# A change to a kernel

A Trainium2 kernel in Tile for eight cores. Each change is traced through the code before it is run; then its result is given, and at the end why.

## The kernel

This version passes the check below.

~~~python
from contextlib import ExitStack
import concourse.bass as bass
import concourse.tile as tile
from concourse import mybir
from concourse.libnrt import (
    PhysicalAddress,
    get_dma_mask_from_physical,
    logical_to_physical_core_id,
)
from concourse.masks import make_identity
AF = mybir.ActivationFunctionType
ALU = mybir.AluOpType
ET = mybir.EngineType
BF = mybir.dt.bfloat16
F32 = mybir.dt.float32
NB = 4
EPS = 1e-5
SCALE = 1.0 / (32.0**0.5)
P = "L0_xattn_"
def input_shard_spec():
    return {
        "x": (("core_a", "core_b", "hbm"), None, None),
        "ctx_1024": (("core_a", "core_b", "hbm"), None, None),
    }
class Jobs:
    def __init__(self):
        self.items = []
    def add(self, release, due, cost, fn):
        self.items.append([release, due, len(self.items), cost, fn])
    def take(self, now, budget):
        while True:
            ready = [i for i in self.items if i[0] <= now]
            if not ready:
                return max(budget, 0.0) if budget > 0 else budget
            best = min(ready, key=lambda i: (i[1], i[2]))
            if budget <= 0 and best[1] > now:
                return budget
            self.items.remove(best)
            best[4]()
            budget -= best[3]
def kernel(tc, ins, outs):
    nc = tc.nc
    x, ctx, out = ins["x"], ins["ctx_1024"], outs[0]
    flat = lambda t: t.flatten().rearrange("(p f) -> p f", p=128)
    recv_d = nc.dram_tensor("recv_d", [3, 7, 128, 2048], BF)
    with (
        tc.sbuf_pool(name="const", bufs=1) as cp,
        tc.sbuf_pool(name="work", bufs=1) as wp,
        tc.psum_pool(name="psum", bufs=1) as pp,
        tc.manual_schedule(engines={ET.PE, ET.Activation, ET.DVE, ET.Pool, ET.SP}),
        ExitStack() as stack,
    ):
        xs = [cp.tile([128, 4, 512], BF, name=f"x{b}") for b in range(NB)]
        cs = [cp.tile([128, 4, 512], BF, name=f"c{b}") for b in range(NB)]
        W = {n: cp.tile([128, 4, 512], BF, name=n) for n in ("Wq", "Wk", "Wv", "Wo")}
        gb_raw = cp.tile([128, 4, 4], BF, name="gb_raw")
        gb = cp.tile([128, 4, 4], F32, name="gb")
        bo = cp.tile([128, 512], BF, name="bo")
        one0 = cp.tile([128, 128], BF, name="one0")
        ident = cp.tile([128, 128], BF, name="ident")
        neghalf = cp.tile([128, 4], F32, name="neghalf")
        recv = cp.tile([128, 7, 2048], BF, name="recv")
        rs = cp.tile([128, NB, 64], F32, name="rs")
        def load_tok(dst, src):
            nc.sync.dma_start(
                out=dst[:].rearrange("p n d -> p (n d)"), in_=flat(src)
            )
        def load_w(n):
            nc.sync.dma_start(
                out=W[n][:], in_=ins[P + n][:, :].rearrange("(d p) h -> p d h", p=128)
            )
        load_tok(cs[0], ctx[0])
        load_tok(xs[0], x[0])
        load_w("Wk")
        for k, n in enumerate(("q_norm_g", "q_norm_b", "kv_norm_g", "kv_norm_b")):
            nc.gpsimd.dma_start(
                out=gb_raw[:, k, :].unsqueeze(2),
                in_=ins[P + n][:].rearrange("(d p) -> p d", p=128).unsqueeze(2),
            )
        load_w("Wq")
        load_w("Wv")
        load_w("Wo")
        nc.vector.memset(bo[:], 0.0)
        nc.vector.memset(one0[:], 0.0)
        nc.vector.memset(one0[0:1, :], 1.0)
        nc.vector.memset(neghalf[:], -0.5)
        nc.sync.dma_start(out=bo[0:1, :], in_=ins[P + "bo"][:].unsqueeze(0))
        for b in range(1, NB):
            load_tok(cs[b], ctx[b])
            load_tok(xs[b], x[b])
        make_identity(nc, ident[:])
        tc_cc = stack.enter_context(
            tc.collective(
                replica_groups=[list(range(8))], shared_outs=[recv_d[:], recv[:]], sems=NB
            )
        )
        def misc(shape, dt=F32):
            return pp.tile(shape, dt, name="misc", tag="misc", bufs=4)
        QT, KT, VA, XT, CT, CTX, CTT, Y = {}, {}, {}, {}, {}, {}, {}, {}
        mv, rstd, nmr, xn = {}, {}, {}, {}
        def ln_stats(b, which, n):
            src = (xs if which == "x" else cs)[b]
            key = (b, which)
            if n == 0:
                mv[key] = wp.tile([128, 4, 2], F32, name="mv", tag="mv", bufs=4)
            st = wp.tile([128, 6], F32, name="st", tag="st", bufs=4)
            nc.vector.bn_stats(st[:], src[:, n, :])
            nc.vector.bn_aggr(mv[key][:, n, :], st[:])
        def ln_rstd(b, which):
            key = (b, which)
            ve = wp.tile([128, 4], F32, name="ve", tag="ve", bufs=4)
            rstd[key] = wp.tile([128, 4], F32, name="rstd", tag="rstd", bufs=4)
            nmr[key] = wp.tile([128, 4], F32, name="nmr", tag="nmr", bufs=4)
            nc.gpsimd.tensor_scalar(
                ve[:], mv[key][:, :, 1], EPS, 0.0, op0=ALU.add, op1=ALU.add
            )
            nc.gpsimd.tensor_tensor(rstd[key][:], ve[:], neghalf[:], op=ALU.pow)
            nc.gpsimd.tensor_scalar(
                ve[:], mv[key][:, :, 0], -1.0, 0.0, op0=ALU.mult, op1=ALU.add
            )
            nc.gpsimd.tensor_tensor(nmr[key][:], ve[:], rstd[key][:], op=ALU.mult)
            xn[key] = wp.tile([128, 4, 512], BF, name="xn", tag="xn" + which, bufs=1)
        def ln_norm(b, which, n, eng):
            key = (b, which)
            src = (xs if which == "x" else cs)[b]
            eng.tensor_scalar(
                xn[key][:, n, :],
                src[:, n, :],
                rstd[key][:, n : n + 1],
                nmr[key][:, n : n + 1],
                op0=ALU.mult,
                op1=ALU.add,
            )
        def job_xt(b, which, d2, act=False):
            T = XT if which == "x" else CT
            if d2 == 0:
                T[b] = wp.tile([128, 4, 512], BF, name="T" + which, tag="T" + which, bufs=1)
            ps = misc([128, 2, 512], BF)
            for j in range(2):
                d = d2 * 2 + j
                for n in range(4):
                    nc.tensor.transpose(
                        ps[:, j, n * 128 : n * 128 + 128],
                        xn[(b, which)][:, n, d * 128 : d * 128 + 128],
                        ident[:],
                    )
            k = 0 if which == "x" else 2
            for j in range(2):
                d = d2 * 2 + j
                g1, b1 = gb[:, k, d : d + 1], gb[:, k + 1, d : d + 1]
                if act and j == 1:
                    nc.scalar.activation(T[b][:, d, :], ps[:, j, :], AF.Identity, bias=b1, scale=g1)
                else:
                    nc.vector.tensor_scalar(T[b][:, d, :], ps[:, j, :], g1, b1, op0=ALU.mult, op1=ALU.add)
        def evac(dst, src, act=False):
            if act:
                nc.scalar.copy(dst, src)
            else:
                nc.vector.tensor_copy(dst, src)
        def job_qk(b, which, m, act=False):
            T, w, D = (XT, "Wq", QT) if which == "q" else (CT, "Wk", KT)
            D[(b, m)] = wp.tile([128, 512], BF, name=which + "T", tag=which + "T", bufs=6)
            ps = misc([128, 512])
            for d in range(4):
                nc.tensor.matmul(
                    ps[:], W[w][:, d, m * 128 : m * 128 + 128], T[b][:, d, :],
                    start=(d == 0), stop=(d == 3),
                )
            evac(D[(b, m)][:], ps[:], act)
        def job_v(b, c, act=False):
            if c == 0:
                VA[b] = wp.tile([128, 4, 16, 33], BF, name="VA", tag="VA", bufs=2)
                nc.gpsimd.memset(VA[b][:, :, :, 32:33], 1.0)
            ps = misc([128, 512])
            for d in range(4):
                nc.tensor.matmul(
                    ps[:], CT[b][:, d, c * 128 : c * 128 + 128], W["Wv"][:, d, :],
                    start=(d == 0), stop=(d == 3),
                )
            evac(VA[b][:, c, :, 0:32], ps[:].rearrange("p (h e) -> p h e", h=16), act)
        avps = {}
        def job_av(b, m, n2, half):
            if half == 0:
                avps[(b, m, n2)] = misc([128, 2, 4, 33])
            ps = avps[(b, m, n2)]
            n = n2 * 2 + half
            for hl in range(4):
                for c in range(4):
                    nc.tensor.matmul(
                        ps[:, half, hl, :],
                        PT[(b, m)][:, c, hl, n * 128 : n * 128 + 128],
                        VA[b][:, c, m * 4 + hl, :],
                        start=(c == 0), stop=(c == 3),
                    )
            if half == 1:
                if m == 0 and n2 == 0:
                    CTX[b] = wp.tile([128, 4, 512], BF, name="ctxo", tag="ctxo", bufs=1)
                r = rs[:, b, m * 16 + n2 * 8 : m * 16 + n2 * 8 + 8]
                nc.vector.reciprocal(r.rearrange("p (n h) -> p n h", n=2), ps[:, :, :, 32])
                nc.vector.tensor_tensor(
                    CTX[b][:, n2 * 2 : n2 * 2 + 2, m * 128 : m * 128 + 128].rearrange(
                        "p n (h e) -> p n h e", h=4
                    ),
                    ps[:, :, :, 0:32],
                    r.rearrange("p (n h) -> p n h", n=2).unsqueeze(3).to_broadcast([128, 2, 4, 32]),
                    op=ALU.mult,
                )
        def job_ct(b, m):
            if m == 0:
                CTT[b] = wp.tile([128, 4, 512], BF, name="ctt", tag="ctt", bufs=3)
            ps = misc([128, 512], BF)
            for n in range(4):
                nc.tensor.transpose(
                    ps[:, n * 128 : n * 128 + 128],
                    CTX[b][:, n, m * 128 : m * 128 + 128],
                    ident[:],
                )
            evac(CTT[b][:, m, :], ps[:])
        def job_wo(b, n):
            if n == 0:
                Y[b] = wp.tile([128, 4, 512], BF, name="y", tag="y", bufs=2)
            ps = misc([128, 512])
            for m in range(4):
                nc.tensor.matmul(
                    ps[:], CTT[b][:, m, n * 128 : n * 128 + 128], W["Wo"][:, m, :],
                    start=(m == 0), stop=False,
                )
            nc.tensor.matmul(ps[:], one0[:], bo[:], start=False, stop=True)
            ge = wp.tile([128, 512], F32, name="ge", tag="ge", bufs=3)
            nc.scalar.activation(ge[:], ps[:], AF.Gelu)
            nc.gpsimd.tensor_tensor(Y[b][:, n, :], ge[:], xs[b][:, n, :], op=ALU.add)
        cc = tc_cc
        def send(b):
            dst_t = recv if b == NB - 1 else recv_d
            for arm in tc.SwitchCoreId([ET.Pool, ET.SP], n=256):
                rank = arm.logical % 8
                if rank == 0:
                    total = 0
                    for r in range(1, 8):
                        ph = logical_to_physical_core_id(arm.logical + r, arm.node_id_4)
                        m = get_dma_mask_from_physical(ph, int(arm) % 128)
                        total += bin(m).count("1")
                    if b == 0:
                        cc.wait_entry_barrier(synchronizes=[recv_d[:], recv[:]])
                    nc.sync.dma_start(
                        out=flat(out[b]), in_=Y[b][:].rearrange("p n d -> p (n d)")
                    )
                    cc.wait_inc(cc.sems[b], total, acquire=[dst_t[:]])
                    for r in range(1, 8):
                        src = dst_t[:, r - 1, :] if b == NB - 1 else dst_t[b, r - 1]
                        nc.sync.dma_start(out=flat(out[4 * r + b]), in_=src)
                else:
                    me = int(arm) % 128
                    tgt = logical_to_physical_core_id(
                        arm.logical - arm.logical % 8, arm.node_id_4
                    )
                    pa = PhysicalAddress.from_phys(tgt, node_id=arm.node_id_4)
                    dst = dst_t[:, rank - 1, :] if b == NB - 1 else dst_t[b, rank - 1]
                    cc.remote_dma(
                        dst,
                        Y[b][:].rearrange("p n d -> p (n d)"),
                        remote_sem=cc.sems[b],
                        pid=pa.pnc,
                        routing_id=pa.rid,
                        dma_engine_mask=get_dma_mask_from_physical(me, tgt),
                    )
        for n in range(4):
            ln_stats(0, "c", n)
        ln_rstd(0, "c")
        for n in range(4):
            ln_stats(0, "x", n)
        nc.vector.tensor_copy(gb[:], gb_raw[:])
        for n in range(4):
            ln_norm(0, "c", n, nc.vector if n % 2 == 0 else nc.gpsimd)
        ln_rstd(0, "x")
        for n in range(4):
            ln_norm(0, "x", n, nc.vector if n % 2 == 0 else nc.gpsimd)
        for d2 in range(2):
            job_xt(0, "c", d2, act=True)
        job_qk(0, "k", 0, act=True)
        for d2 in range(2):
            job_xt(0, "x", d2, act=True)
        job_qk(0, "q", 0, act=True)
        jobs = Jobs()
        STEPS = 32 * NB
        PT = {}
        sps = {}
        def scores(t):
            b, s = divmod(t, 32)
            m, r = divmod(s, 8)
            c, pr = divmod(r, 2)
            ps = pp.tile([128, 2, 512], F32, name="S", tag="S", bufs=2)
            for j in range(2):
                hl = pr * 2 + j
                nc.tensor.matmul(
                    ps[:, j, :],
                    KT[(b, m)][hl * 32 : hl * 32 + 32, c * 128 : c * 128 + 128],
                    QT[(b, m)][hl * 32 : hl * 32 + 32, :],
                    start=True, stop=True,
                )
            sps[t] = ps
        def expo(t):
            b, s = divmod(t, 32)
            m, r = divmod(s, 8)
            c, pr = divmod(r, 2)
            if r == 0:
                PT[(b, m)] = wp.tile([128, 4, 4, 512], BF, name="PT", tag="PT", bufs=2)
            nc.scalar.activation(
                PT[(b, m)][:, c, pr * 2 : pr * 2 + 2, :], sps[t][:], AF.Exp, scale=SCALE
            )
        for b in range(NB):
            t0 = 32 * b
            if b > 0:
                for d2 in range(2):
                    jobs.add(t0 - 21, t0 - 14, 0.45, lambda b=b, d2=d2: job_xt(b, "c", d2))
                for d2 in range(2):
                    jobs.add(t0 - 17, t0 - 10, 0.45, lambda b=b, d2=d2: job_xt(b, "x", d2))
            for m in range(4):
                if b > 0 or m > 0:
                    jobs.add(t0 - 12, t0 + 8 * m - 4, 0.87, lambda b=b, m=m: job_qk(b, "k", m))
                    jobs.add(t0 - 12, t0 + 8 * m - 3, 0.87, lambda b=b, m=m: job_qk(b, "q", m))
            for c in range(4):
                jobs.add(t0 - 8, t0 + 3 + c, 0.87, lambda b=b, c=c: job_v(b, c))
            for m in range(4):
                e = t0 + 8 * m + 9
                for n2 in range(2):
                    for half in range(2):
                        k = n2 * 2 + half
                        jobs.add(e, e + 1 + k, 0.45, lambda b=b, m=m, n2=n2, half=half: job_av(b, m, n2, half))
                jobs.add(e + 5, e + 6, 0.22, lambda b=b, m=m: job_ct(b, m))
        gelu_at = {0: 76, 1: 76, 2: 108, 3: 999}
        budget = 0.0
        scores(0)
        for t in range(STEPS):
            b, s = divmod(t, 32)
            expo(t)
            if t + 1 < STEPS:
                scores(t + 1)
            if b + 1 < NB:
                if s < 4:
                    ln_stats(b + 1, "c", s)
                elif s < 8:
                    ln_stats(b + 1, "x", s - 4)
                if s == 4:
                    ln_rstd(b + 1, "c")
                if s == 8:
                    ln_rstd(b + 1, "x")
                if 5 <= s < 9:
                    ln_norm(b + 1, "c", s - 5, nc.gpsimd)
                if 9 <= s < 13:
                    ln_norm(b + 1, "x", s - 9, nc.gpsimd)
            budget = jobs.take(t, budget + 0.72)
            for bb in range(NB):
                if gelu_at[bb] == t:
                    for n in range(4):
                        job_wo(bb, n)
                    send(bb)
        jobs.take(10**6, 10**6)
        for n in range(4):
            job_wo(NB - 1, n)
        send(NB - 1)
~~~

## The check

Each version is built for the chip and then run in the instruction-level simulator with its race detector on. The run must end, and the outputs must be finite and agree with the reference within bounds. A version can fail by a data race, a semaphore race, a deadlock, NaN or inf, wrong values, a read of memory that it has not written, or a refusal by the build. The simulator fills memory that was never written with NaN and refuses most reads of bytes that still belong to an earlier tile. Tile gives a tile its slot at its first write; tiles of one tag take their slots in the order in which the code first writes them, while other ready work may be reordered; a deadlock over slots is found when the kernel is built.

## Change 1, to the kernel above

~~~diff
--- before.py
+++ after.py
@@ -56,7 +56,6 @@
         gb_raw = cp.tile([128, 4, 4], BF, name="gb_raw")
         gb = cp.tile([128, 4, 4], F32, name="gb")
         bo = cp.tile([128, 512], BF, name="bo")
-        one0 = cp.tile([128, 128], BF, name="one0")
         ident = cp.tile([128, 128], BF, name="ident")
         neghalf = cp.tile([128, 4], F32, name="neghalf")
         recv = cp.tile([128, 7, 2048], BF, name="recv")
@@ -69,33 +68,38 @@
             nc.sync.dma_start(
                 out=W[n][:], in_=ins[P + n][:, :].rearrange("(d p) h -> p d h", p=128)
             )
-        load_tok(cs[0], ctx[0])
-        load_tok(xs[0], x[0])
-        load_w("Wk")
         for k, n in enumerate(("q_norm_g", "q_norm_b", "kv_norm_g", "kv_norm_b")):
-            nc.gpsimd.dma_start(
+            nc.scalar.dma_start(
                 out=gb_raw[:, k, :].unsqueeze(2),
                 in_=ins[P + n][:].rearrange("(d p) -> p d", p=128).unsqueeze(2),
             )
+        for n in range(4):
+            nc.sync.dma_start(
+                out=xs[0][:, n, :], in_=x[0].rearrange("(p n) d -> p n d", n=4)[:, n, :]
+            )
+        for n in range(4):
+            nc.sync.dma_start(
+                out=cs[0][:, n, :], in_=ctx[0].rearrange("(p n) d -> p n d", n=4)[:, n, :]
+            )
         load_w("Wq")
+        load_w("Wk")
         load_w("Wv")
+        load_tok(cs[1], ctx[1])
+        load_tok(xs[1], x[1])
         load_w("Wo")
-        nc.vector.memset(bo[:], 0.0)
-        nc.vector.memset(one0[:], 0.0)
-        nc.vector.memset(one0[0:1, :], 1.0)
-        nc.vector.memset(neghalf[:], -0.5)
-        nc.sync.dma_start(out=bo[0:1, :], in_=ins[P + "bo"][:].unsqueeze(0))
-        for b in range(1, NB):
+        nc.sync.dma_start(out=bo[:], in_=ins[P + "bo"][:].unsqueeze(0).to_broadcast([128, 512]))
+        for b in range(2, NB):
             load_tok(cs[b], ctx[b])
             load_tok(xs[b], x[b])
+        nc.vector.memset(neghalf[:], -0.5)
         make_identity(nc, ident[:])
         tc_cc = stack.enter_context(
             tc.collective(
-                replica_groups=[list(range(8))], shared_outs=[recv_d[:], recv[:]], sems=NB
+                replica_groups=[list(range(8))], shared_outs=[recv_d[:], recv[:]], sems=NB + 1
             )
         )
         def misc(shape, dt=F32):
-            return pp.tile(shape, dt, name="misc", tag="misc", bufs=4)
+            return pp.tile(shape, dt, name="misc", tag="misc", bufs=2)
         QT, KT, VA, XT, CT, CTX, CTT, Y = {}, {}, {}, {}, {}, {}, {}, {}
         mv, rstd, nmr, xn = {}, {}, {}, {}
         def ln_stats(b, which, n):
@@ -106,31 +110,41 @@
             st = wp.tile([128, 6], F32, name="st", tag="st", bufs=4)
             nc.vector.bn_stats(st[:], src[:, n, :])
             nc.vector.bn_aggr(mv[key][:, n, :], st[:])
-        def ln_rstd(b, which):
+        def ln_rstd(b, which, lo=0, hi=4):
             key = (b, which)
+            if lo == 0:
+                rstd[key] = wp.tile([128, 4], F32, name="rstd", tag="rstd", bufs=4)
+                xn[key] = wp.tile([128, 4, 512], BF, name="xn", tag="xn" + which, bufs=1)
             ve = wp.tile([128, 4], F32, name="ve", tag="ve", bufs=4)
-            rstd[key] = wp.tile([128, 4], F32, name="rstd", tag="rstd", bufs=4)
+            nc.vector.tensor_scalar(
+                ve[:, lo:hi], mv[key][:, lo:hi, 1], EPS, None, op0=ALU.add
+            )
+            nc.gpsimd.tensor_tensor(
+                rstd[key][:, lo:hi], ve[:, lo:hi], neghalf[:, lo:hi], op=ALU.pow
+            )
+        def ln_shift(b, which):
+            key = (b, which)
+            t = wp.tile([128, 4], F32, name="nm", tag="nm", bufs=4)
             nmr[key] = wp.tile([128, 4], F32, name="nmr", tag="nmr", bufs=4)
             nc.gpsimd.tensor_scalar(
-                ve[:], mv[key][:, :, 1], EPS, 0.0, op0=ALU.add, op1=ALU.add
-            )
-            nc.gpsimd.tensor_tensor(rstd[key][:], ve[:], neghalf[:], op=ALU.pow)
-            nc.gpsimd.tensor_scalar(
-                ve[:], mv[key][:, :, 0], -1.0, 0.0, op0=ALU.mult, op1=ALU.add
-            )
-            nc.gpsimd.tensor_tensor(nmr[key][:], ve[:], rstd[key][:], op=ALU.mult)
-            xn[key] = wp.tile([128, 4, 512], BF, name="xn", tag="xn" + which, bufs=1)
-        def ln_norm(b, which, n, eng):
+                t[:], mv[key][:, :, 0], -1.0, 0.0, op0=ALU.mult, op1=ALU.add
+            )
+            nc.gpsimd.tensor_tensor(nmr[key][:], t[:], rstd[key][:], op=ALU.mult)
+        def ln_norm(b, which, n, pool=True):
             key = (b, which)
             src = (xs if which == "x" else cs)[b]
-            eng.tensor_scalar(
-                xn[key][:, n, :],
-                src[:, n, :],
-                rstd[key][:, n : n + 1],
-                nmr[key][:, n : n + 1],
-                op0=ALU.mult,
-                op1=ALU.add,
-            )
+            if pool:
+                nc.gpsimd.tensor_scalar(
+                    xn[key][:, n, :], src[:, n, :],
+                    rstd[key][:, n : n + 1], nmr[key][:, n : n + 1],
+                    op0=ALU.mult, op1=ALU.add,
+                )
+            else:
+                nc.vector.tensor_scalar(
+                    xn[key][:, n, :], src[:, n, :],
+                    mv[key][:, n, 0:1], rstd[key][:, n : n + 1],
+                    op0=ALU.subtract, op1=ALU.mult,
+                )
         def job_xt(b, which, d2, act=False):
             T = XT if which == "x" else CT
             if d2 == 0:
@@ -216,22 +230,35 @@
                     ident[:],
                 )
             evac(CTT[b][:, m, :], ps[:])
+        H, G = {}, {}
+        projected = set()
         def job_wo(b, n):
             if n == 0:
-                Y[b] = wp.tile([128, 4, 512], BF, name="y", tag="y", bufs=2)
+                H[b] = wp.tile([128, 4, 512], BF, name="h", tag="h", bufs=2)
             ps = misc([128, 512])
             for m in range(4):
                 nc.tensor.matmul(
                     ps[:], CTT[b][:, m, n * 128 : n * 128 + 128], W["Wo"][:, m, :],
-                    start=(m == 0), stop=False,
-                )
-            nc.tensor.matmul(ps[:], one0[:], bo[:], start=False, stop=True)
-            ge = wp.tile([128, 512], F32, name="ge", tag="ge", bufs=3)
-            nc.scalar.activation(ge[:], ps[:], AF.Gelu)
-            nc.gpsimd.tensor_tensor(Y[b][:, n, :], ge[:], xs[b][:, n, :], op=ALU.add)
+                    start=(m == 0), stop=(m == 3),
+                )
+            nc.vector.tensor_tensor(H[b][:, n, :], ps[:], bo[:], op=ALU.add)
+            if n == 3:
+                projected.add(b)
+        def gelu(b, lo=0, hi=4, eng=None):
+            if lo == 0:
+                G[b] = wp.tile([128, 4, 512], BF, name="ge", tag="ge", bufs=2)
+                Y[b] = wp.tile([128, 4, 512], BF, name="y", tag="y", bufs=2)
+            nc.scalar.activation(G[b][:, lo:hi, :], H[b][:, lo:hi, :], AF.Gelu)
+            (eng or nc.gpsimd).tensor_tensor(
+                Y[b][:, lo:hi, :], G[b][:, lo:hi, :], xs[b][:, lo:hi, :], op=ALU.add
+            )
         cc = tc_cc
-        def send(b):
-            dst_t = recv if b == NB - 1 else recv_d
+        first_send = [True]
+        def send(b, piece=0, lo=0, hi=4):
+            last = b == NB - 1
+            dst_t = recv if last else recv_d
+            sem = cc.sems[b + piece]
+            L, R = lo * 512, hi * 512
             for arm in tc.SwitchCoreId([ET.Pool, ET.SP], n=256):
                 rank = arm.logical % 8
                 if rank == 0:
@@ -240,122 +267,174 @@
                         ph = logical_to_physical_core_id(arm.logical + r, arm.node_id_4)
                         m = get_dma_mask_from_physical(ph, int(arm) % 128)
                         total += bin(m).count("1")
-                    if b == 0:
+                    if first_send[0]:
                         cc.wait_entry_barrier(synchronizes=[recv_d[:], recv[:]])
                     nc.sync.dma_start(
-                        out=flat(out[b]), in_=Y[b][:].rearrange("p n d -> p (n d)")
-                    )
-                    cc.wait_inc(cc.sems[b], total, acquire=[dst_t[:]])
-                    for r in range(1, 8):
-                        src = dst_t[:, r - 1, :] if b == NB - 1 else dst_t[b, r - 1]
-                        nc.sync.dma_start(out=flat(out[4 * r + b]), in_=src)
+                        out=flat(out[b])[:, L:R],
+                        in_=Y[b][:].rearrange("p n d -> p (n d)")[:, L:R],
+                    )
+                    cc.wait_inc(
+                        sem, total, acquire=[recv[:, :, L:R] if last else recv_d[b]]
+                    )
+                    if last:
+                        for r in range(1, 8):
+                            nc.sync.dma_start(
+                                out=flat(out[4 * r + b])[:, L:R], in_=recv[:, r - 1, L:R]
+                            )
+                    else:
+                        for r in range(1, 8):
+                            nc.sync.dma_start(out=flat(out[4 * r + b]), in_=recv_d[b, r - 1])
                 else:
                     me = int(arm) % 128
                     tgt = logical_to_physical_core_id(
                         arm.logical - arm.logical % 8, arm.node_id_4
                     )
                     pa = PhysicalAddress.from_phys(tgt, node_id=arm.node_id_4)
-                    dst = dst_t[:, rank - 1, :] if b == NB - 1 else dst_t[b, rank - 1]
+                    dst = recv[:, rank - 1, L:R] if last else recv_d[b, rank - 1]
                     cc.remote_dma(
                         dst,
-                        Y[b][:].rearrange("p n d -> p (n d)"),
-                        remote_sem=cc.sems[b],
+                        Y[b][:].rearrange("p n d -> p (n d)")[:, L:R],
+                        remote_sem=sem,
                         pid=pa.pnc,
                         routing_id=pa.rid,
                         dma_engine_mask=get_dma_mask_from_physical(me, tgt),
                     )
+            first_send[0] = False
+        def tail():
+            b = NB - 1
+            H[b] = wp.tile([128, 4, 512], BF, name="h", tag="h", bufs=2)
+            acc = {}
+            for n2 in range(2):
+                acc[n2] = pp.tile([128, 2, 512], F32, name="S", tag="S", bufs=3)
+                for j in range(2):
+                    n = n2 * 2 + j
+                    for m in range(3):
+                        nc.tensor.matmul(
+                            acc[n2][:, j, :], CTT[b][:, m, n * 128 : n * 128 + 128],
+                            W["Wo"][:, m, :], start=(m == 0), stop=False,
+                        )
+            warm = wp.tile([128, 1], F32, name="warm", tag="warm", bufs=1)
+            nc.scalar.activation(warm[:], neghalf[:, 0:1], AF.Gelu)
+            for n2 in range(2):
+                for half in range(2):
+                    job_av(b, 3, n2, half)
+            for n2 in range(2):
+                ps = misc([128, 2, 128], BF)
+                for j in range(2):
+                    n = n2 * 2 + j
+                    nc.tensor.transpose(
+                        ps[:, j, :], CTX[b][:, n, 384:512], ident[:]
+                    )
+                evac(CTT[b][:, 3, n2 * 256 : n2 * 256 + 256], ps[:].rearrange("p j q -> p (j q)"))
+                for j in range(2):
+                    n = n2 * 2 + j
+                    nc.tensor.matmul(
+                        acc[n2][:, j, :], CTT[b][:, 3, n * 128 : n * 128 + 128],
+                        W["Wo"][:, 3, :], start=False, stop=True,
+                    )
+                for j in range(2):
+                    n = n2 * 2 + j
+                    nc.vector.tensor_tensor(H[b][:, n, :], acc[n2][:, j, :], bo[:], op=ALU.add)
+                    gelu(b, n, n + 1, nc.vector)
+                send(b, n2, n2 * 2, n2 * 2 + 2)
+        nc.vector.tensor_copy(gb[:], gb_raw[:])
+        for n in range(4):
+            ln_stats(0, "x", n)
+            if n % 2 == 1:
+                ln_rstd(0, "x", n - 1, n + 1)
         for n in range(4):
             ln_stats(0, "c", n)
-        ln_rstd(0, "c")
+            ln_norm(0, "x", n, pool=False)
+            if n % 2 == 1:
+                ln_rstd(0, "c", n - 1, n + 1)
+        for d2 in range(2):
+            job_xt(0, "x", d2, act=True)
         for n in range(4):
-            ln_stats(0, "x", n)
-        nc.vector.tensor_copy(gb[:], gb_raw[:])
-        for n in range(4):
-            ln_norm(0, "c", n, nc.vector if n % 2 == 0 else nc.gpsimd)
-        ln_rstd(0, "x")
-        for n in range(4):
-            ln_norm(0, "x", n, nc.vector if n % 2 == 0 else nc.gpsimd)
+            ln_norm(0, "c", n, pool=False)
+        job_qk(0, "q", 0, act=True)
         for d2 in range(2):
             job_xt(0, "c", d2, act=True)
         job_qk(0, "k", 0, act=True)
-        for d2 in range(2):
-            job_xt(0, "x", d2, act=True)
-        job_qk(0, "q", 0, act=True)
         jobs = Jobs()
-        STEPS = 32 * NB
+        GR = 16 * NB
         PT = {}
         sps = {}
-        def scores(t):
-            b, s = divmod(t, 32)
-            m, r = divmod(s, 8)
-            c, pr = divmod(r, 2)
-            ps = pp.tile([128, 2, 512], F32, name="S", tag="S", bufs=2)
-            for j in range(2):
-                hl = pr * 2 + j
-                nc.tensor.matmul(
-                    ps[:, j, :],
-                    KT[(b, m)][hl * 32 : hl * 32 + 32, c * 128 : c * 128 + 128],
-                    QT[(b, m)][hl * 32 : hl * 32 + 32, :],
-                    start=True, stop=True,
-                )
-            sps[t] = ps
-        def expo(t):
-            b, s = divmod(t, 32)
-            m, r = divmod(s, 8)
-            c, pr = divmod(r, 2)
-            if r == 0:
+        def scores(g):
+            b, s = divmod(g, 16)
+            m, c = divmod(s, 4)
+            for pr in range(2):
+                ps = pp.tile([128, 2, 512], F32, name="S", tag="S", bufs=3)
+                sps[(g, pr)] = ps
+                for j in range(2):
+                    hl = pr * 2 + j
+                    nc.tensor.matmul(
+                        ps[:, j, :],
+                        KT[(b, m)][hl * 32 : hl * 32 + 32, c * 128 : c * 128 + 128],
+                        QT[(b, m)][hl * 32 : hl * 32 + 32, :],
+                        start=True, stop=True,
+                    )
+        def expo(g):
+            b, s = divmod(g, 16)
+            m, c = divmod(s, 4)
+            if c == 0:
                 PT[(b, m)] = wp.tile([128, 4, 4, 512], BF, name="PT", tag="PT", bufs=2)
-            nc.scalar.activation(
-                PT[(b, m)][:, c, pr * 2 : pr * 2 + 2, :], sps[t][:], AF.Exp, scale=SCALE
-            )
+            for pr in range(2):
+                nc.scalar.activation(
+                    PT[(b, m)][:, c, pr * 2 : pr * 2 + 2, :], sps[(g, pr)][:], AF.Exp, scale=SCALE
+                )
         for b in range(NB):
-            t0 = 32 * b
+            g0 = 16 * b
             if b > 0:
                 for d2 in range(2):
-                    jobs.add(t0 - 21, t0 - 14, 0.45, lambda b=b, d2=d2: job_xt(b, "c", d2))
+                    jobs.add(g0 - 11, g0 - 7, 0.53, lambda b=b, d2=d2: job_xt(b, "c", d2))
                 for d2 in range(2):
-                    jobs.add(t0 - 17, t0 - 10, 0.45, lambda b=b, d2=d2: job_xt(b, "x", d2))
+                    jobs.add(g0 - 9, g0 - 5, 0.53, lambda b=b, d2=d2: job_xt(b, "x", d2))
             for m in range(4):
                 if b > 0 or m > 0:
-                    jobs.add(t0 - 12, t0 + 8 * m - 4, 0.87, lambda b=b, m=m: job_qk(b, "k", m))
-                    jobs.add(t0 - 12, t0 + 8 * m - 3, 0.87, lambda b=b, m=m: job_qk(b, "q", m))
+                    jobs.add(g0 - 8, g0 + 4 * m - 3, 1.06, lambda b=b, m=m: job_qk(b, "k", m))
+                    jobs.add(g0 - 6, g0 + 4 * m - 2, 1.06, lambda b=b, m=m: job_qk(b, "q", m))
             for c in range(4):
-                jobs.add(t0 - 8, t0 + 3 + c, 0.87, lambda b=b, c=c: job_v(b, c))
+                jobs.add(g0 - 6, g0 + 1 + c, 1.06, lambda b=b, c=c: job_v(b, c))
             for m in range(4):
-                e = t0 + 8 * m + 9
+                if b == NB - 1 and m == 3:
+                    continue
+                e = g0 + 4 * m + 5
                 for n2 in range(2):
                     for half in range(2):
-                        k = n2 * 2 + half
-                        jobs.add(e, e + 1 + k, 0.45, lambda b=b, m=m, n2=n2, half=half: job_av(b, m, n2, half))
-                jobs.add(e + 5, e + 6, 0.22, lambda b=b, m=m: job_ct(b, m))
-        gelu_at = {0: 76, 1: 76, 2: 108, 3: 999}
+                        jobs.add(e, e + n2 * 2 + half, 0.41,
+                                 lambda b=b, m=m, n2=n2, half=half: job_av(b, m, n2, half))
+                jobs.add(e + 4, e + 4, 0.27, lambda b=b, m=m: job_ct(b, m))
+            if b < NB - 1:
+                for n in range(4):
+                    jobs.add(g0 + 22, g0 + 23 + n, 1.06, lambda b=b, n=n: job_wo(b, n))
+        gelus = [(0, 1), (2,)]
         budget = 0.0
         scores(0)
-        for t in range(STEPS):
-            b, s = divmod(t, 32)
-            expo(t)
-            if t + 1 < STEPS:
-                scores(t + 1)
+        for g in range(GR):
+            b, s = divmod(g, 16)
+            expo(g)
             if b + 1 < NB:
                 if s < 4:
                     ln_stats(b + 1, "c", s)
+                    if s == 3:
+                        ln_rstd(b + 1, "c")
+                        ln_shift(b + 1, "c")
+                        for n in range(4):
+                            ln_norm(b + 1, "c", n)
                 elif s < 8:
                     ln_stats(b + 1, "x", s - 4)
-                if s == 4:
-                    ln_rstd(b + 1, "c")
-                if s == 8:
-                    ln_rstd(b + 1, "x")
-                if 5 <= s < 9:
-                    ln_norm(b + 1, "c", s - 5, nc.gpsimd)
-                if 9 <= s < 13:
-                    ln_norm(b + 1, "x", s - 9, nc.gpsimd)
-            budget = jobs.take(t, budget + 0.72)
-            for bb in range(NB):
-                if gelu_at[bb] == t:
-                    for n in range(4):
-                        job_wo(bb, n)
+                    if s == 7:
+                        ln_rstd(b + 1, "x")
+                        ln_shift(b + 1, "x")
+                        for n in range(4):
+                            ln_norm(b + 1, "x", n)
+            budget = jobs.take(g, budget + 1.6)
+            if gelus and projected.issuperset(gelus[0]):
+                for bb in gelus.pop(0):
+                    gelu(bb)
                     send(bb)
+                budget = jobs.take(g, budget + 3.0)
+            if g + 1 < GR:
+                scores(g + 1)
         jobs.take(10**6, 10**6)
-        for n in range(4):
-            job_wo(NB - 1, n)
-        send(NB - 1)
+        tail()
~~~

### Trace

1. Hunks in order.
 - `one0` removed; `bo` filled by a broadcast DMA over 128 partitions.
 - Norm parameters load on `nc.scalar`; `xs[0]` and `cs[0]` load in four slices each; `Wq` now precedes `Wk`.
 - `sems=NB + 1`; PSUM tag `misc` 4→2, tag `S` 2→3.
 - `ln_rstd` takes halves and `ln_shift` is split off; `ln_norm` gains a VectorE form with subtract then mult.
 - `job_wo` writes `H` through a bias add; `gelu` writes `G` and `Y`.
 - `send` gains pieces, with `cc.sems[b + piece]` and slices of `recv`; the barrier follows `first_send`.
 - `tail` is new; the step loop goes by groups of two S tiles, and `scores(g + 1)` moves to the end of the step.

2. PSUM space. An S tile is `[128, 2, 512]` F32, 4096 bytes, two banks; three take 6 banks. A `misc` tile is at most 2 KiB: `[128, 512]` F32 is 2048, `[128, 2, 512]` BF is 2048, and `[128, 2, 4, 33]` F32 is 1056. Two take 2 banks. The sum is 8 of 8 banks.

3. Can two `misc` slots deadlock? `job_av` half 0 opens a tile and half 1 closes it. Jobs due between them may take the other slot. Each other job allocates one tile, fills it and evacuates it itself, so one free slot suffices. Could two `avps` tiles be open together? For one m the due values are e, e+1, e+2, e+3, so (n2=0, half 1) comes before (n2=1, half 0). The next m has e+4, hence later dues. Only one stays open, and `tail` runs its halves in sequence.

4. S slots. `scores(0)` takes A and B. In step g, `expo(g)` reads both; `scores(g+1)` takes C, then A, after the step's jobs. Every writer needs only an earlier exp to finish. In `tail`, `acc[0]` and `acc[1]` take two of three slots after `expo(63)`; nothing else needs S then. No cycle appears.

5. Are K and Q ready when `scores(g+1)` is traced? For b=0, m=1 the k due is 1 and q due is 2; scores(4) is traced at the end of g=3, after `take(3)`. `take` runs due jobs regardless of budget when `best[1] <= now`, so both are done. For b=1, m=0, g0=16: k due 13, q due 14, scores(16) traced at the end of g=15. For m=3: dues 25 and 26, needed at the end of 27. These close by the due rule.

6. Transposes before projections, b=1: job_xt "c" due 9, "x" due 11; release 5 and 7. Norm of c is traced at s=3 and of x at s=7, before `take` of that step. Can job_qk k (release 8, due 13) run before xt c (due 9)? No, the least due goes first. Job q releases at 10 with due 14, after xt x with due 11. Job_v releases at 10 with due 17, after xt c.

7. Reuse of `Tx`, `Tc`, bufs=1. XT[1] is first written at g=7 or later. Old XT[0] readers are job_qk(0, q, m), last due 10 for m=3 (g0+4·3−2). job_xt(1,"x") due 11 follows in due order, but releases at 7; least due goes first, so q due 10, released long before, goes first. CT[0]: k m=3 due 9, inserted before job_xt(1,"c") of due 9; the tie goes to `i[2]`, the insertion number, and b=0 is lower. job_v(0, c) dues 1..4. No late reader of the old tile.

8. `qT`/`kT`, bufs=6. At b=1, m=0..3 are written from step 8 on. Live: K(0,2), K(0,3) and K(1,0..3) make six. K(1,2) displaces K(0,0), and K(1,3) displaces K(0,1), whose scores are traced by the end of step 6. K(1,2) can run no earlier than 8. Q likewise. Next K(2,0), at g≥24, displaces K(1,2), which serves groups 24 to 27. Scores(27) is traced at step 26. Is that a deadlock? The count: writes are in order 1,0;1,1;…; K(2,0) is the ninth index 8, displacing index 2 = K(0,2). K(1,2) is index 6, displaced by index 12, K(3,0), at step 40 or later. Fine.

9. `PT`, bufs=2. PT(b,m+2) is first written by `expo(4(m+2))`, at e+3 for e=4m+5. job_av of m has dues e to e+3. Half 3 of m=0 is due at 8 while `expo(8)` is traced at the start of g=8, before `take(8)`. So PT(0,2) may be first written in code before the last av read of PT(0,0). Is it a deadlock? The jobs release at e=5 with budget. `expo(8)` waits on ScalarE for the release of PT(0,0), which needs job_av half 3, traced later on TensorE. TensorE ahead of it holds `scores(8)` (end of step 7), needing an S slot freed by `expo(7)`: earlier ScalarE work. Then av matmuls need VA and PT(0,0), and `misc` slots evacuated by VectorE. In job_av nothing waits on ScalarE beyond that point: with act false, evacuations are VectorE. So a late reader is not a cycle by queues, provided that a reader traced after the new tile's first write is accepted. Whether it occurs must be counted.

10. Budget count, 1.6 a step; take loops while budget>0. g=0: released jobs (b=0) are k/q for m=1..3, v 0..3: ten at 1.06. Order: k1(1), v0(1), q1(2), v1(2), v2(3), v3(4), k2(5), q2(6), k3(9), q3(10). g=0: 1.6 → k1 .54, v0 −.52. g=1: 1.08 → q1 .02, v1 −1.04. g=2: .56 → v2 −.5. g=3: 1.1 → v3 .04, k2 −1.02. g=4: .58 → q2 −.48. g=5: 1.12; av00(5) .71, av01(6) .30, av(7) −.11. g=6: 1.49 → av(8) 1.08; k3(9) .02, xt c(9) −.51. So m=0 finishes at step 6, before `expo(8)`.

11. m=1: e=9, released at 9, dues 9 to 12; `expo(12)` is traced at g=12 before take(12). g=7: 1.09 → xt c .56, q3 −.5. g=8: 1.1 → xt x(11) .57, xt x .04, k(1,0)(13) −1.02. Job_ct(0,0), e+4=9, releases at 9. g=9: .58 → ct(due 9) or av(9): av has earlier insertion? m=0's ct was inserted earlier: ct .31, av −.1, and av due 9 is the one run. g=10: 1.5 → av 1.09, av .68, av .27 (dues 10–12), then k or q −.79. Finished by 10. Competing early dues are few.

12. Later batches: m=2 e=13, `expo(16)`; m=3 e=17, `expo(20)`. g=11: .81 → q(1,0)(14) −.25, with k(1,0) already run. g=12: 1.35 → next least due: k(1,1)(17)… .29, v/q −.77. g=13: .83 → ct(0,1) .56, av .15, av −.26. g=14: 1.34 → av, av .52, next −.54. Done. m=3 at 17: g=15, 16 spend on v and q; g=17 starts near 1: ct(17) and av's, g=18 the rest. The last av is due 20, run by 18 since the dues 17..20 precede most others. Competing due ≤19 are v's (17–20) and k(1,1), q(1,1), partly run; two steps of 1.6 plus 19 give 4.8 for 1.64 of av plus about 4.24 of v less those already run at 11–16 (about 5 jobs in steps 12, 14, 15, 16). Closes; and by step 9 a late one is a code-order matter only.

13. `CTX`, bufs=1. CTX(1) is first written by av(1,0), released at 21; ct(0,3) is due 21, lower insertion than av due 21, so it runs first. Next `CTT`, bufs=3: CTT(3) written by ct(3,0), g≥57; job_wo(0) dues 23–26. Fine. `VA`, bufs=2: VA(2), first at 26, displaces VA(0), read until 18–20.

14. `H`, `G`, `Y`. H(2) at g≥54 displaces H(0), read by `gelu(0)`, traced when batches 0 and 1 are projected (about 38–42). Tail's H(3) displaces H(1). Y(2) displaces Y(0), sent already; Y(3) displaces Y(1). If `gelu(2)` fires within the loop (wo(2) dues 55–58, forced by 58), `gelus` is empty before `tail`.

15. `xn` with bufs=1, b=1: `ln_rstd(1,"c")` norms at g=3 need xn(0,c) transposed already. Startup job_xt runs first. At b=2, norm at g=19, xt(1,c) at 6–7. First write order closes. `rstd` at b=0 is written in halves and `neghalf` is memset first. At startup `xn` and `rstd` exist from lo=0 and norm x runs after both x halves. `ve` in the lo=2 half is a fresh tile with only columns 2:4 written and read.

16. `tail` accumulation. Each `acc[n2][:, j, :]` is 512 F32, a whole bank, so its start flag clears only its own bank, as the Trainium skill's PSUM page states for the zero region. The group stays open across av and transposes into other banks. `gelu(b, n, n+1)` allocates G and Y only at n=0. CTT(3,3) is written per half before its matmul; m 0..2 come from ct jobs, the last of them flushed by `take(10**6, ...)`. PT(3,3) is filled through `expo(63)`.

17. In av, four regions of one bank each use start, in sequence; each group ends before the next begins, so clearing bits costs nothing.

18. Semaphores. Pieces 0 and 1 of b=3 use sems 3 and 4, five allotted. Does the rank 0 arm wait on a total for a semaphore all seven senders raise? Yes: one remote DMA per sender per semaphore. Ordering against the entry: the first send is b=0, and `first_send` flips after its arms, so the barrier stays in one call. Acquire covers `recv[:, :, L:R]`, exactly the bytes read next.

19. New operands. `tensor_scalar(..., EPS, None, op0=ALU.add)` is on VectorE in F32. Subtract then mult takes two F32 `[P,1]` scalars. `nc.gpsimd` touches H-free operands: G, xs and Y in SBUF. `bo[:]` broadcast has stride 0 on the source only; the DMA page permits repeated sources. No cast, so the sync queue is legal; `gb_raw` on scalar is BF to BF. The bias add reads one PSUM input.

20. Precision: H and G in BF cost about 2^-9 relative each, with the output in BF already. Forecast: no fault was met. The riskiest access is the PT slot reuse at `expo`, closed by the job counts of steps 10 to 12; the remaining doubt is the split wait of `send` in the tail. The change is expected to pass.

Verdict before the run: it passes the check (chance of passing: 77 in 100).

### Result

The version passed the check.

## Why change 1 passed

A near version read memory that it had not written, or went out of bounds:

~~~text
concourse.bass_interp.WorkerFailure: Worker process crashed during simulation: 1 (exit code 1), 2 (exit code 1), 3 (exit code 1), 4 (exit code 1), 5 (exit code 1), 6 (exit code 1), 7 (exit code 1), 8 (exit code 1)
Worker 1 raised RuntimeError: Attempt to read data for sbuf tensor h_1742 (id: 146) accessed memory that's partially uninitialized
(The other workers' errors are in this exception's `raised`, and on stderr.)
~~~

From that version to this one:

~~~diff
--- before.py
+++ after.py
@@ -232,4 +232,5 @@
             evac(CTT[b][:, m, :], ps[:])
         H, G = {}, {}
+        projected = set()
         def job_wo(b, n):
             if n == 0:
@@ -242,4 +243,6 @@
                 )
             nc.vector.tensor_tensor(H[b][:, n, :], ps[:], bo[:], op=ALU.add)
+            if n == 3:
+                projected.add(b)
         def gelu(b, lo=0, hi=4, eng=None):
             if lo == 0:
@@ -405,5 +408,5 @@
                 for n in range(4):
                     jobs.add(g0 + 22, g0 + 23 + n, 1.06, lambda b=b, n=n: job_wo(b, n))
-        gelu_at = {38: (0, 1), 60: (2,)}
+        gelus = [(0, 1), (2,)]
         budget = 0.0
         scores(0)
@@ -427,6 +430,6 @@
                             ln_norm(b + 1, "x", n)
             budget = jobs.take(g, budget + 1.6)
-            if g in gelu_at:
-                for bb in gelu_at[g]:
+            if gelus and projected.issuperset(gelus[0]):
+                for bb in gelus.pop(0):
                     gelu(bb)
                     send(bb)
~~~

The riskiest place is `gelu(b)`, which reads all four quarters of `H[b]`; `job_wo(b, n)` writes them one at a time as jobs. For b=1 these jobs are released at 38 and due at 39 to 42.

The near version called `gelu(0)` and `gelu(1)` at the fixed step 38. A hand count with the printed costs starts `take(38)` at 1.37: `job_wo(1, 0)` leaves 0.31 and `job_wo(1, 1)` leaves -0.75. The next due is 40, so `take` returns with two quarters of `H[1]` written. The message says `h_1742` was "partially uninitialized"; that this is `H[1]` is likely, since it gives no batch. `H[0]` was due by 26, and `H[2]` by 58, before step 60.

In the step loop this version calls `gelu` only if `projected.issuperset(gelus[0])`, and `projected.add(b)` runs only at `n == 3`, the last due of the four. By hand count the first pair fires at 41. Due jobs run regardless of budget, so both groups fire before `tail`.

The deciding rule, from the code and the check: a read traced before its writer has no writer to depend on, since dependencies follow the order in which the code issues accesses.

On a chip. No chip run of this version is shown, and a pass in the simulator leaves that open.

The trace in hindsight. The forecast was right. Step 14 comes nearest: it places `gelu(0)` "when batches 0 and 1 are projected (about 38–42)", but checks slot reuse and never asks whether all quarters of `H[1]` are written. Step 20 instead calls PT reuse the riskiest access.

Step 12 is false in "g=11: .81 → q(1,0)(14)": that job ran at g=10, and g=11 runs `k(1,1)`. It is false again at g=12, "k(1,1)(17)… .29": that is `v(1,0)`. The budgets stand. Its "g=15, 16 spend on v and q" is false too: no q runs there; the jobs are `v(1,2)`, `v(1,3)` and `k(1,2)`. Its "due ≤19 are v's (17–20)" includes a due of 20.

Step 8's "K(2,0), at g≥24, displaces K(1,2)" is false; it displaces K(0,2), as that step then finds.

Step 19's "No cast" rests on input dtypes that are not printed. The result settles step 20's doubt about the split wait.

To carry over. When a consumer of a whole tile moves to a fixed step while budgeted jobs write its parts, compare that step with the last writer's due, or find the flag that the last writer sets.
